# Chunk 0: eight small tables loaded whole and looked up by one-hot matmuls, with fields reordered, warm-up matmuls added and schedule tables redrawn

A Trainium2 kernel in raw Bass, reviewed for correctness before it was run.

## The reference

~~~python
import numpy as np
import jax
import jax.numpy as jnp
def _softmax(x, axis=-1):
    return jax.nn.softmax(x, axis=axis)
def _gelu(x):
    return jax.nn.gelu(x, approximate=True)
def _silu(x):
    return jax.nn.silu(x)
def _sigmoid(x):
    return jax.nn.sigmoid(x)
def _layernorm(x, axis=-1, eps=1e-05):
    m = jnp.mean(x, axis=axis, keepdims=True)
    v = jnp.var(x, axis=axis, keepdims=True)
    return (x - m) / jnp.sqrt(v + eps)
def _scatter_add(tgt, idx, src, axis=0):
    return tgt.at[idx].add(src)
def _segment_sum(src, seg, n):
    return jax.ops.segment_sum(src, seg, n)
kernel_name = 'mk_dlrm_tower_d1_rec_r8_cc7332'
def setup_inputs(seed: int=0):
    np.random.seed(seed)
    _w = jnp.asarray
    def _rec_inputs():
        import jax
        import jax.numpy as jnp
        _tk = jax.random.key(seed)
        dense_ctx = jax.random.normal(jax.random.fold_in(_tk, 190), (512, 16), jnp.float32)
        ids = jnp.stack([jax.random.randint(jax.random.fold_in(_tk, 200 + f), (512,), 0, v, jnp.int32) for f, v in enumerate([125000, 1000, 12500, 1000, 1250, 12500, 12500, 1000, 12500, 125000, 1250, 1250, 12500, 1250, 1000, 1000, 1250, 125000, 12500, 1000, 1000, 1250, 1250, 12500, 12500, 1250, 1000, 1000, 1000, 1000, 1250, 1000])], axis=1)
        tbl_0 = 0.05 * jax.random.normal(jax.random.fold_in(_tk, 500 + 0), (125000, 64), jnp.float32)
        tbl_1 = 0.05 * jax.random.normal(jax.random.fold_in(_tk, 500 + 1), (1000, 64), jnp.float32)
        tbl_2 = 0.05 * jax.random.normal(jax.random.fold_in(_tk, 500 + 2), (12500, 64), jnp.float32)
        tbl_3 = 0.05 * jax.random.normal(jax.random.fold_in(_tk, 500 + 3), (1000, 64), jnp.float32)
        tbl_4 = 0.05 * jax.random.normal(jax.random.fold_in(_tk, 500 + 4), (1250, 64), jnp.float32)
        tbl_5 = 0.05 * jax.random.normal(jax.random.fold_in(_tk, 500 + 5), (12500, 64), jnp.float32)
        tbl_6 = 0.05 * jax.random.normal(jax.random.fold_in(_tk, 500 + 6), (12500, 64), jnp.float32)
        tbl_7 = 0.05 * jax.random.normal(jax.random.fold_in(_tk, 500 + 7), (1000, 64), jnp.float32)
        tbl_8 = 0.05 * jax.random.normal(jax.random.fold_in(_tk, 500 + 8), (12500, 64), jnp.float32)
        tbl_9 = 0.05 * jax.random.normal(jax.random.fold_in(_tk, 500 + 9), (125000, 64), jnp.float32)
        tbl_10 = 0.05 * jax.random.normal(jax.random.fold_in(_tk, 500 + 10), (1250, 64), jnp.float32)
        tbl_11 = 0.05 * jax.random.normal(jax.random.fold_in(_tk, 500 + 11), (1250, 64), jnp.float32)
        tbl_12 = 0.05 * jax.random.normal(jax.random.fold_in(_tk, 500 + 12), (12500, 64), jnp.float32)
        tbl_13 = 0.05 * jax.random.normal(jax.random.fold_in(_tk, 500 + 13), (1250, 64), jnp.float32)
        tbl_14 = 0.05 * jax.random.normal(jax.random.fold_in(_tk, 500 + 14), (1000, 64), jnp.float32)
        tbl_15 = 0.05 * jax.random.normal(jax.random.fold_in(_tk, 500 + 15), (1000, 64), jnp.float32)
        tbl_16 = 0.05 * jax.random.normal(jax.random.fold_in(_tk, 500 + 16), (1250, 64), jnp.float32)
        tbl_17 = 0.05 * jax.random.normal(jax.random.fold_in(_tk, 500 + 17), (125000, 64), jnp.float32)
        tbl_18 = 0.05 * jax.random.normal(jax.random.fold_in(_tk, 500 + 18), (12500, 64), jnp.float32)
        tbl_19 = 0.05 * jax.random.normal(jax.random.fold_in(_tk, 500 + 19), (1000, 64), jnp.float32)
        tbl_20 = 0.05 * jax.random.normal(jax.random.fold_in(_tk, 500 + 20), (1000, 64), jnp.float32)
        tbl_21 = 0.05 * jax.random.normal(jax.random.fold_in(_tk, 500 + 21), (1250, 64), jnp.float32)
        tbl_22 = 0.05 * jax.random.normal(jax.random.fold_in(_tk, 500 + 22), (1250, 64), jnp.float32)
        tbl_23 = 0.05 * jax.random.normal(jax.random.fold_in(_tk, 500 + 23), (12500, 64), jnp.float32)
        tbl_24 = 0.05 * jax.random.normal(jax.random.fold_in(_tk, 500 + 24), (12500, 64), jnp.float32)
        tbl_25 = 0.05 * jax.random.normal(jax.random.fold_in(_tk, 500 + 25), (1250, 64), jnp.float32)
        tbl_26 = 0.05 * jax.random.normal(jax.random.fold_in(_tk, 500 + 26), (1000, 64), jnp.float32)
        tbl_27 = 0.05 * jax.random.normal(jax.random.fold_in(_tk, 500 + 27), (1000, 64), jnp.float32)
        tbl_28 = 0.05 * jax.random.normal(jax.random.fold_in(_tk, 500 + 28), (1000, 64), jnp.float32)
        tbl_29 = 0.05 * jax.random.normal(jax.random.fold_in(_tk, 500 + 29), (1000, 64), jnp.float32)
        tbl_30 = 0.05 * jax.random.normal(jax.random.fold_in(_tk, 500 + 30), (1250, 64), jnp.float32)
        tbl_31 = 0.05 * jax.random.normal(jax.random.fold_in(_tk, 500 + 31), (1000, 64), jnp.float32)
        _rk = jax.random.fold_in(_tk, 7)
        W_top1 = 0.0441942 * jax.random.normal(jax.random.fold_in(_tk, 801), (512, 512), jnp.float32)
        W_top2 = 0.0441942 * jax.random.normal(jax.random.fold_in(_tk, 802), (512, 256), jnp.float32)
        W_top3 = 0.0625 * jax.random.normal(jax.random.fold_in(_tk, 803), (256, 1), jnp.float32)
        b_top1 = jnp.zeros((512,), jnp.float32)
        b_top2 = jnp.zeros((256,), jnp.float32)
        return (dense_ctx, ids, tbl_0, tbl_1, tbl_2, tbl_3, tbl_4, tbl_5, tbl_6, tbl_7, tbl_8, tbl_9, tbl_10, tbl_11, tbl_12, tbl_13, tbl_14, tbl_15, tbl_16, tbl_17, tbl_18, tbl_19, tbl_20, tbl_21, tbl_22, tbl_23, tbl_24, tbl_25, tbl_26, tbl_27, tbl_28, tbl_29, tbl_30, tbl_31, W_top1, b_top1, W_top2, b_top2, W_top3)
    dense_ctx, ids, tbl_0, tbl_1, tbl_2, tbl_3, tbl_4, tbl_5, tbl_6, tbl_7, tbl_8, tbl_9, tbl_10, tbl_11, tbl_12, tbl_13, tbl_14, tbl_15, tbl_16, tbl_17, tbl_18, tbl_19, tbl_20, tbl_21, tbl_22, tbl_23, tbl_24, tbl_25, tbl_26, tbl_27, tbl_28, tbl_29, tbl_30, tbl_31, W_top1, b_top1, W_top2, b_top2, W_top3 = _rec_inputs()
    def _L0_rec_setup():
        import jax, jax.numpy as jnp
        import numpy as np
        FIELDS = 32
        EMBED = 64
        BATCH = 1024
        PAIR = FIELDS * (FIELDS - 1) // 2
        def _pair_ids(fields):
            pairs = np.array([(i, j) for i in range(fields - 1) for j in range(i + 1, fields)], dtype=np.int32)
            return (jnp.asarray(pairs[:, 0]), jnp.asarray(pairs[:, 1]))
        key = jax.random.key(seed)
        k1, k2 = jax.random.split(key)
        inputs = jax.random.normal(k1, (BATCH, FIELDS, EMBED), dtype=jnp.float32)
        w = 0.05 * jax.random.normal(k2, (PAIR, EMBED, EMBED), dtype=jnp.float32)
        return {'inputs': inputs, 'w': w}
    _L0_rec_all = _L0_rec_setup()
    _L0_rec_in = {k: v for k, v in _L0_rec_all.items() if k in ('w',)}
    del _L0_rec_all
    return {'dense_ctx': dense_ctx, 'ids': ids, 'tbl_0': tbl_0, 'tbl_1': tbl_1, 'tbl_2': tbl_2, 'tbl_3': tbl_3, 'tbl_4': tbl_4, 'tbl_5': tbl_5, 'tbl_6': tbl_6, 'tbl_7': tbl_7, 'tbl_8': tbl_8, 'tbl_9': tbl_9, 'tbl_10': tbl_10, 'tbl_11': tbl_11, 'tbl_12': tbl_12, 'tbl_13': tbl_13, 'tbl_14': tbl_14, 'tbl_15': tbl_15, 'tbl_16': tbl_16, 'tbl_17': tbl_17, 'tbl_18': tbl_18, 'tbl_19': tbl_19, 'tbl_20': tbl_20, 'tbl_21': tbl_21, 'tbl_22': tbl_22, 'tbl_23': tbl_23, 'tbl_24': tbl_24, 'tbl_25': tbl_25, 'tbl_26': tbl_26, 'tbl_27': tbl_27, 'tbl_28': tbl_28, 'tbl_29': tbl_29, 'tbl_30': tbl_30, 'tbl_31': tbl_31, 'W_top1': W_top1, 'b_top1': b_top1, 'W_top2': W_top2, 'b_top2': b_top2, 'W_top3': W_top3, 'L0_rec_w': _L0_rec_in['w']}
def reference(dense_ctx, ids, tbl_0, tbl_1, tbl_2, tbl_3, tbl_4, tbl_5, tbl_6, tbl_7, tbl_8, tbl_9, tbl_10, tbl_11, tbl_12, tbl_13, tbl_14, tbl_15, tbl_16, tbl_17, tbl_18, tbl_19, tbl_20, tbl_21, tbl_22, tbl_23, tbl_24, tbl_25, tbl_26, tbl_27, tbl_28, tbl_29, tbl_30, tbl_31, W_top1, b_top1, W_top2, b_top2, W_top3, L0_rec_w):
    import jax
    import jax.numpy as jnp
    def _L0_rec_ref(inputs, w):
        import jax, jax.numpy as jnp
        import numpy as np
        FIELDS = 32
        EMBED = 64
        BATCH = 1024
        PAIR = FIELDS * (FIELDS - 1) // 2
        def _pair_ids(fields):
            pairs = np.array([(i, j) for i in range(fields - 1) for j in range(i + 1, fields)], dtype=np.int32)
            return (jnp.asarray(pairs[:, 0]), jnp.asarray(pairs[:, 1]))
        ids_x, ids_y = _pair_ids(FIELDS)
        p = inputs[:, ids_x, :]
        q = inputs[:, ids_y, :]
        pw = jnp.einsum('bpi,pij->bpj', p, w)
        out = jnp.einsum('bpj,bpj->bp', pw, q)
        return out
    e = jnp.stack([tbl_0[ids[:, 0]], tbl_1[ids[:, 1]], tbl_2[ids[:, 2]], tbl_3[ids[:, 3]], tbl_4[ids[:, 4]], tbl_5[ids[:, 5]], tbl_6[ids[:, 6]], tbl_7[ids[:, 7]], tbl_8[ids[:, 8]], tbl_9[ids[:, 9]], tbl_10[ids[:, 10]], tbl_11[ids[:, 11]], tbl_12[ids[:, 12]], tbl_13[ids[:, 13]], tbl_14[ids[:, 14]], tbl_15[ids[:, 15]], tbl_16[ids[:, 16]], tbl_17[ids[:, 17]], tbl_18[ids[:, 18]], tbl_19[ids[:, 19]], tbl_20[ids[:, 20]], tbl_21[ids[:, 21]], tbl_22[ids[:, 22]], tbl_23[ids[:, 23]], tbl_24[ids[:, 24]], tbl_25[ids[:, 25]], tbl_26[ids[:, 26]], tbl_27[ids[:, 27]], tbl_28[ids[:, 28]], tbl_29[ids[:, 29]], tbl_30[ids[:, 30]], tbl_31[ids[:, 31]]], axis=1)
    z = _L0_rec_ref(e, L0_rec_w)
    z = z.reshape(z.shape[0], -1)
    h = jnp.concatenate([z, dense_ctx], axis=1)
    h = jnp.maximum(h @ W_top1 + b_top1, 0.0)
    h = jnp.maximum(h @ W_top2 + b_top2, 0.0)
    y = h @ W_top3
    return y
_drawn_inputs = setup_inputs
def setup_inputs(seed=0):
    import zlib
    import numpy as np
    out = dict(_drawn_inputs(seed))
    spreads = {'b_top1': (0.0, 0.1), 'b_top2': (0.0, 0.1)}
    factors = {'tbl_0': 6.385,
     'tbl_1': 6.276,
     'tbl_2': 6.088,
     'tbl_3': 6.251,
     'tbl_4': 4.962,
     'tbl_5': 6.122,
     'tbl_6': 5.944,
     'tbl_7': 5.289,
     'tbl_8': 5.962,
     'tbl_9': 5.735,
     'tbl_10': 6.242,
     'tbl_11': 5.129,
     'tbl_12': 5.207,
     'tbl_13': 5.271,
     'tbl_14': 5.662,
     'tbl_15': 5.547,
     'tbl_16': 5.424,
     'tbl_17': 6.175,
     'tbl_18': 5.146,
     'tbl_19': 5.368,
     'tbl_20': 5.792,
     'tbl_21': 5.583,
     'tbl_22': 5.76,
     'tbl_23': 6.19,
     'tbl_24': 6.027,
     'tbl_25': 5.515,
     'tbl_26': 5.587,
     'tbl_27': 6.062,
     'tbl_28': 5.813,
     'tbl_29': 5.884,
     'tbl_30': 5.893,
     'tbl_31': 5.97}
    for name, (base, spread) in spreads.items():
        noise = np.random.default_rng([zlib.crc32(name.encode()), seed]).standard_normal(out[name].shape)
        drawn = base * np.exp(spread * noise) if base else spread * noise
        out[name] = jnp.asarray(drawn.astype(out[name].dtype))
    for name, factor in factors.items():
        out[name] = (out[name] * factor).astype(out[name].dtype)
    return out
~~~

## The kernel before

This version passed the check below.

~~~python
from contextlib import ExitStack
import numpy as np
import concourse.bass as bass
from concourse import mybir
F32 = mybir.dt.float32
I32 = mybir.dt.int32
U32 = mybir.dt.uint32
ALU = mybir.AluOpType
ACT = mybir.ActivationFunctionType
AXIS = mybir.AxisListType
P = 128
FIELDS = 32
EMB = 64
BATCH = 512
BCH = BATCH // P
DENSE = 16
BH = P // 2
H1, H2 = 512, 256
N1, N2 = H1 // P, H2 // P
KP = FIELDS // 2
UNITS = []
for _j in range(KP // 4):
    UNITS += [("four", _k, 4 * _m) for _k in range(4 * _j, 4 * _j + 4) for _m in range(_j)]
    UNITS += [("a", 4 * _j + 3, 4 * _j), ("b", 4 * _j + 3, 4 * _j)]
NU = len(UNITS)
NS = BCH * NU
TURNED = [2, 3, 5, 9, 10, 11, 12, 13, 18, 19, 20, 21, 22, 26, 28, 29]
SUMMED = [u for u in range(NU) if u not in TURNED]
NT, NA = len(TURNED), len(SUMMED)
ZCH = 4
ZA = 2
Z_ORDER = [z for z in range(ZCH) if z >= ZA] + list(range(ZA))
assert NU == 32 and NT == 16 and all(UNITS[u][0] == "four" for u in TURNED)
assert ZCH * P == FIELDS * (FIELDS - 1) // 2 + DENSE
TURN_AT = [[2, 3, 7, 9, 10, 11, 12, 16, 17, 18, 20, 21, 22, 29, 30, 31], [5, 6, 7, 10, 11, 12, 13, 15, 18, 20, 22, 23, 25, 26, 29, 31], [2, 3, 7, 8, 9, 10, 11, 14, 17, 18, 23, 26, 27, 29, 30, 31], [0, 5, 6, 10, 11, 12, 13, 14, 15, 16, 17, 18, 19, 20, 24, 26]]
ORDER = []
for _c in range(BCH):
    _b, _a = iter(TURNED), iter(SUMMED)
    ORDER += [next(_b) if _i in TURN_AT[_c] else next(_a) for _i in range(NU)]
STEP = {(_t // NU, _u): _t for _t, _u in enumerate(ORDER)}
ROWS = [[('act', 4), ('act', 7), ('dve', 7), ('dve', 9), ('act', 12), ('act', 15), ('dve', 17), ('dve', 26), ('act', 16), ('dve', 33), ('act', 20), ('act', 27), ('act', 29), ('act', 30), ('act', 35), ('act', 36)], [('act', 40), ('dve', 39), ('act', 43), ('dve', 45), ('dve', 52), ('act', 44), ('act', 50), ('act', 51), ('act', 56), ('dve', 56), ('act', 57), ('dve', 66), ('act', 61), ('dve', 69), ('act', 64), ('act', 64)], [('act', 72), ('act', 75), ('dve', 71), ('dve', 73), ('act', 75), ('act', 78), ('act', 80), ('act', 81), ('pool', 28), ('dve', 89), ('pool', 30), ('act', 94), ('act', 95), ('dve', 98), ('act', 100), ('dve', 100)], [('pool', None), ('act', 106), ('pool', None), ('act', 107), ('act', 111), ('pool', None), ('pool', None), ('dve', 112), ('pool', None), ('pool', None), ('dve', 119), ('pool', None), ('act', 121), ('dve', 123), ('act', 125), ('pool', None)]]
Z_LAST = 31
def step_a(a):
    return STEP[a // NA, SUMMED[a % NA]]
def step_b(b):
    return STEP[b // NT, TURNED[b % NT]]
def row_summer(b):
    return ROWS[b // NT][b % NT][0]
def rows_done(b, engine):
    return sum(row_summer(v) == engine for v in range(b + 1))
STREAMS_B = ((0, 3, 1, 0), (3, 0, 2, 3))
def slot_of(u, bank, slot):
    kind, k, m = UNITS[u]
    if kind == "four":
        return k, m + slot, False
    if kind == "a":
        return m + (slot + 3) % 4, m + slot, False
    x, y = STREAMS_B[bank][slot], bank + slot // 2 + slot % 2
    return m + x, m + y, x == y
def z_row(u, bank, slot, r):
    if u in TURNED:
        b = TURNED.index(u)
        return (ZA + b // 8) * P + b % 8 * 16 + 8 * bank + 2 * slot + r
    return slot % 2 * P + 32 * (2 * bank + slot // 2) + 2 * SUMMED.index(u) + r
UR = 3
PR = 9
RB = 10
EC = 2
WU = 4
W_AT_ONCE = 2
XN = [1, 4, 4, 4]
GROUPS = [(c, k, XN[c]) for c in range(BCH) for k in range(0, KP, XN[c])]
NG = len(GROUPS)
X_AT = [[-1, -1, -1, -1, 1, 2, 3, 4, 6, 7, 10, 12, 15, 16, 19, 24], [28, 33, 39, 48], [60, 61, 71, 74], [91, 92, 98, 109]]
MLP_AT = [(7, 15, 27, 37, 54), (8, 9, 34, 38, 45), (14, 15, 19, 23, 27)]
X_STEPS = [at for of_chunk in X_AT for at in of_chunk]
USERS = [((c + 1) * NU + at, what, c) for c in range(BCH - 1) for what, at in zip(("l1a", "l1b", "l2", "l3"), MLP_AT[c][1:])]
USERS += [((BCH - 1) * NU + Z_LAST, "z", BCH - 1)] + [(NS, what, BCH - 1) for what in ("l1a", "l2", "l3")]
USERS.sort(key=lambda v: (v[0], v[2]))
PLACE = {v[1:]: i for i, v in enumerate(USERS)}
TURNS = {t: [] for t in range(-1, NS)}
for _g, _t in enumerate(X_STEPS):
    TURNS[_t].append(("x", _g))
for _c in range(BCH - 1):
    TURNS[(_c + 1) * NU + MLP_AT[_c][0]].append(("z", _c))
for _t, _what, _c in USERS:
    if _t < NS:
        TURNS[_t].append((_what, _c))
FILLS = []
for _t in range(-1, NS):
    FILLS += [("u", _t)] if _t >= 0 else []
    FILLS += [v for v in TURNS[_t] if v[0] == "x" or v[0] == "z" and v[1] < BCH - 1]
FILL = {v: i for i, v in enumerate(FILLS)}
NF = len(FILLS)
GROUP_OF = {(c, k + i): g for g, (c, k, n) in enumerate(GROUPS) for i in range(n)}
SUMS_AT = ((3, 10, 11, 18, 20, 22, 28), (1, 6, 7, 11, 21, 22, 24, 25), (1, 7, 15, 19, 26), (0, 1, 10, 27, 31))
SUMS_LATE = 2
SUMS, _a = {}, 0
for _t in range(NS):
    if _t % NU in SUMS_AT[_t // NU]:
        SUMS[_t] = [a for a in range(_a, BCH * NA) if step_a(a) <= _t - SUMS_LATE and a // NA == _a // NA]
        _a += len(SUMS[_t])
SUMS[NS] = list(range(_a, BCH * NA))
Z_LATE = [2, 1, 1, 116]
Z_OUT = [Z_LATE[c] + min(t for t in SUMS if (c + 1) * NA - 1 in SUMS[t]) for c in range(BCH - 1)]
def dlrm_tower(nc, tables, ids, w, dense, w1, b1, w2, b2, w3, ident, out):
    with ExitStack() as ctx:
        def sb(name, shape, dt=F32):
            return ctx.enter_context(nc.sbuf_tensor(name, shape, dt))
        def ps(name, shape):
            return ctx.enter_context(nc.psum_tensor(name, shape, F32))
        def sem(name):
            return ctx.enter_context(nc.semaphore(name))
        idx = sb("idx", [P, BCH, FIELDS], I32)
        identity = sb("identity", [P, P])
        emb = sb("emb", [P, EC, FIELDS, EMB])
        eT = sb("eT", [P, EC, KP, P])
        ws = sb("ws", [P, NU, 4, P])
        prod = sb("prod", [P, PR, 2, 4, P])
        turned = sb("turned", [P, RB, 2 * 4 * 2, EMB])
        zB = sb("zB", [P, 2, NT * 16])
        select = sb("select", [P, 64])
        zT = sb("zT", [P, ZCH, BATCH])
        w1s = sb("w1s", [P, ZCH, H1])
        w2s = sb("w2s", [P, N1, H2])
        w3s = sb("w3s", [P, N2])
        b1s = sb("b1s", [P, N1])
        b2s = sb("b2s", [P, N2])
        h1 = sb("h1", [P, N1, P])
        h2 = sb("h2", [P, N2, P])
        y = sb("y", [1, BATCH])
        pu = ps("pu", [P, UR, 2, 4, P])
        pt = ps("pt", [P, 4, P])
        pz = ps("pz", [P, ZA, P])
        s_idx = sem("idx_in")
        s_ident = sem("identity_in")
        s_emb = [sem(f"emb_in{i}") for i in range(BCH * KP)]
        s_w = [sem(f"w_in{i}") for i in range(NU // WU)]
        s_dense = sem("dense_in")
        s_mlp = sem("mlp_in")
        zeroed = sem("select_zeroed")
        selected = sem("select_ready")
        xt_ready = sem("transposed")
        zt_ready = sem("z_transposed")
        pt_read = sem("pt_read")
        xt_read = sem("xt_read")
        zt_read = sem("zt_read")
        rows_act = sem("rows_by_scalar")
        rows_dve = sem("rows_by_vector")
        halved = sem("halved_by_gpsimd")
        rows_pool = sem("rows_by_gpsimd")
        u_ready = sem("u_ready")
        mult_done = sem("mult_done")
        sum_done = sem("sum_done")
        z_out = sem("z_in_sbuf")
        h1_ready = sem("h1_ready")
        h1_dve = sem("h1_by_vector")
        h2_ready = sem("h2_ready")
        h2_dve = sem("h2_by_vector")
        y_ready = sem("y_ready")
        stored = sem("stored")
        block = ctx.enter_context(nc.Block())
        last = BCH - 1
        def cols(c):
            return slice(c * P, (c + 1) * P)
        def by_vector(c, n, of):
            return c == last and n >= of // 2
        def l1_out(c, n):
            if c < last or n == 0:
                return pt[:, n, :]
            return pu[:, (NF + 1) % UR, 0, 0, :] if n == 1 else pu[:, NF % UR, n - 2, 0, :]
        def l2_out(c, n):
            return pu[:, (NF + 1) % UR, 1, 0, :] if by_vector(c, n, N2) else pt[:, n, :]
        def turned_over(fill, n):
            return pu[:, FILL[fill] % UR, :, 0:(n + 1) // 2, :].rearrange("p h s b -> p h (s b)")[:, :, 0:n * BH] \
                .rearrange("p h (i b) -> p i h b", b=BH)
        def slot_free(engine, fill):
            if FILL[fill] >= UR:
                what, v = FILLS[FILL[fill] - UR]
                if what == "u":
                    engine.wait_ge(mult_done, v + 1)
                elif what == "x":
                    engine.wait_ge(xt_read, v + 1)
                else:
                    engine.wait_ge(zt_read, v + 1)
        @block.sync
        def _(sp):
            sp.dma_start(idx[:], ids).then_inc(s_idx, 16)
            sp.dma_start(identity[:], ident).then_inc(s_ident, 16)
            for g in range(NU // WU):
                if g >= W_AT_ONCE:
                    sp.wait_ge(s_emb[2 * (g - W_AT_ONCE) + 1], 16 * 2)
                sp.dma_start(ws[:, g * WU:(g + 1) * WU, :, :].rearrange("p u s i -> p (u s i)"),
                             w[:, g * WU:(g + 1) * WU, :, :].rearrange("p u s i -> p (u s i)")).then_inc(s_w[g], 16)
            sp.wait_ge(s_emb[KP - 1], 16 * 2)
            sp.dma_start(zT[:, 0:ZA, :], dense).then_inc(s_dense, 16)
            sp.dma_start(w1s[:], w1).then_inc(s_mlp, 16)
            sp.dma_start(w2s[:], w2).then_inc(s_mlp, 16)
            sp.dma_start(w3s[:], w3).then_inc(s_mlp, 16)
            sp.dma_start(b1s[:], b1).then_inc(s_mlp, 16)
            sp.dma_start(b2s[:], b2).then_inc(s_mlp, 16)
            sp.wait_ge(pt_read, len(USERS))
            sp.dma_start(out, y[:]).then_inc(stored, 16)
            sp.wait_ge(stored, 16)
        @block.gpsimd
        def _(pool):
            def row_sums(b):
                pool.wait_ge(mult_done, step_b(b) + 1)
                if b >= 2 * NT:
                    pool.wait_ge(zt_ready, b // NT - 1)
                halves = rows_done(b - 1, "pool") * 5
                t = turned[:, b % RB, :, :]
                for i in range(5):
                    n = EMB >> i + 1
                    if i:
                        pool.wait_ge(halved, halves + i)
                    nc.gpsimd.tensor_tensor(t[:, :, 0:n], t[:, :, 0:n], t[:, :, n:2 * n], ALU.add).then_inc(halved, 1)
                pool.wait_ge(halved, halves + 5)
                z = zB[:, b // NT % 2, b % NT * 16:b % NT * 16 + 16]
                nc.gpsimd.tensor_tensor(z, t[:, :, 0], t[:, :, 1], ALU.add).then_inc(rows_pool, 1)
            pool.wait_ge(s_idx, 16)
            for c in range(BCH):
                for x in range(FIELDS):
                    if c:
                        pool.wait_ge(u_ready, (c - 1) * NU + x + 1)
                    if c >= EC and x == 0:
                        pool.wait_ge(mult_done, (c - EC + 1) * NU)
                    nc.gpsimd.indirect_dma_start(
                        out=emb[:, c % EC, x, :], out_offset=None, in_=tables[x],
                        in_offset=bass.IndirectOffsetOnAxis(ap=idx[:, c, x:x + 1].bitcast(U32), axis=0),
                    ).then_inc(s_emb[c * KP + x // 2], 16)
                    for b in range((c - 1) * NT, c * NT):
                        if c and ROWS[b // NT][b % NT] == ("pool", x):
                            row_sums(b)
            for b in range(last * NT, BCH * NT):
                if row_summer(b) == "pool":
                    row_sums(b)
        @block.scalar
        def _(act):
            def copy_x(g):
                c, k, n = GROUPS[g]
                act.wait_ge(xt_ready, g + 1)
                if c >= EC:
                    act.wait_ge(mult_done, (c - EC + 1) * NU)
                nc.scalar.copy(eT[:, c % EC, k:k + n, :].rearrange("p i (h b) -> p i h b", h=2),
                               turned_over(("x", g), n)).then_inc(xt_read, 1)
            def row_sums(b, half):
                act.wait_ge(mult_done, step_b(b) + 1)
                if b >= 2 * NT:
                    act.wait_ge(zt_ready, b // NT - 1)
                for v in range(8 * half, 8 * half + 8):
                    t = turned[:, b % RB, v, :]
                    i = nc.scalar.activation(t, t, ACT.Copy, accum_out=zB[:, b // NT % 2, b % NT * 16 + v:b % NT * 16 + v + 1])
                if half:
                    i.then_inc(rows_act, 1)
            def copy_z(c):
                act.wait_ge(zt_ready, c + 1)
                if c < last:
                    nc.scalar.copy(zT[:, ZA:ZCH, cols(c)].rearrange("p i (h b) -> p i h b", h=2),
                                   turned_over(("z", c), ZCH - ZA)).then_inc(zt_read, 1)
                else:
                    nc.scalar.copy(zT[:, ZA:ZCH, cols(c)], pt[:, 0:ZCH - ZA, :]).then_inc(pt_read, 1)
            def layer1(c, half):
                act.wait_ge(h1_ready, 2 * c + half + 1)
                act.wait_ge(s_mlp, 16 * 5)
                if c:
                    act.wait_ge(h2_ready, c)
                for n in range(2 * half, 2 * half + 2):
                    i = nc.scalar.activation(h1[:, n, :], l1_out(c, n), ACT.Relu, bias=b1s[:, n:n + 1])
                i.then_inc(pt_read, 1)
            def layer2(c):
                act.wait_ge(h2_ready, c + 1)
                if c:
                    act.wait_ge(y_ready, c)
                for n in range(N2):
                    if not by_vector(c, n, N2):
                        i = nc.scalar.activation(h2[:, n, :], l2_out(c, n), ACT.Relu, bias=b2s[:, n:n + 1])
                i.then_inc(pt_read, 1)
            def layer3(c):
                act.wait_ge(y_ready, c + 1)
                nc.scalar.copy(y[:, cols(c)], pt[0:1, 0, :]).then_inc(pt_read, 1)
            def through_pt(what, v):
                if what == "x":
                    copy_x(v)
                elif what == "z":
                    copy_z(v)
                elif what == "l1a":
                    layer1(v, 0)
                elif what == "l1b":
                    layer1(v, 1)
                elif what == "l2":
                    layer2(v)
                else:
                    layer3(v)
            for t in range(-1, NS):
                for user in TURNS.get(t, ()):
                    through_pt(*user)
                for b in range(BCH * NT):
                    for half in range(2):
                        if row_summer(b) == "act" and t == min(ROWS[b // NT][b % NT][1], NS - NU + Z_LAST - 1):
                            row_sums(b, half)
            layer1(last, 0)
            layer2(last)
            layer3(last)
        @block.vector
        def _(dve):
            nc.vector.memset(select[:], 0.0).then_inc(zeroed, 1)
            dve.wait_ge(zeroed, 1)
            nc.vector.memset(select[0:EMB, 30:31], 1.0).then_inc(selected, 1)
            nc.vector.memset(select[EMB:P, 31:32], 1.0).then_inc(selected, 1)
            def multiply(t):
                c, i = t // NU, ORDER[t]
                kind, k, m = UNITS[i]
                u = pu[:, FILL["u", t] % UR, :, :, :]
                dve.wait_ge(u_ready, t + 1)
                if i in TURNED:
                    b = c * NT + TURNED.index(i)
                    if b >= RB:
                        dve.wait_ge(rows_act, rows_done(b - RB, "act"))
                        dve.wait_ge(rows_dve, rows_done(b - RB, "dve"))
                        if rows_done(b - RB, "pool"):
                            dve.wait_ge(rows_pool, rows_done(b - RB, "pool"))
                    for f in range(m, m + 4):
                        dve.wait_ge(s_emb[c * KP + f], 16 * 2)
                    e = emb[:, c % EC:c % EC + 1, 2 * m:2 * m + 8, :].rearrange("p o f i -> p o (f i)").broadcast_to([P, 2, 4 * P])
                    nc.vector.tensor_tensor(turned[:, b % RB, :, :].rearrange("p (x f) i -> p x (f i)", x=2),
                                            u.rearrange("p x s i -> p x (s i)"), e, ALU.mult).then_inc(mult_done, 1)
                    return
                a = c * NA + SUMMED.index(i)
                p = prod[:, a % PR, :, :, :]
                dve.wait_ge(xt_read, GROUP_OF[c, k] + 1)
                if a >= PR:
                    dve.wait_ge(sum_done, a - PR + 1)
                if kind == "b":
                    e = eT[:, c % EC, m, :]
                    e = bass.AP(e.tensor, e.offset, [e.ap[0], [P, 2], [P, 2], [1, 2 * P]])
                    nc.vector.tensor_tensor(p.rearrange("p x (h s) b -> p x h (s b)", h=2),
                                            u.rearrange("p x (h s) b -> p x h (s b)", h=2), e, ALU.mult).then_inc(mult_done, 1)
                else:
                    e = eT[:, c % EC:c % EC + 1, m:m + 4, :].rearrange("p o s b -> p o (s b)").broadcast_to([P, 2, 4 * P])
                    nc.vector.tensor_tensor(p.rearrange("p x s b -> p x (s b)"), u.rearrange("p x s b -> p x (s b)"), e,
                                            ALU.mult).then_inc(mult_done, 1)
            def row_sums(b):
                dve.wait_ge(mult_done, step_b(b) + 1)
                if b >= 2 * NT:
                    dve.wait_ge(zt_ready, b // NT - 1)
                nc.vector.tensor_reduce(zB[:, b // NT % 2, b % NT * 16:b % NT * 16 + 16], turned[:, b % RB, :, :],
                                        axis=AXIS.X, op=ALU.add).then_inc(rows_dve, 1)
            def z_rows(c):
                dve.wait_ge(s_dense, 16)
                dve.wait_ge(sum_done, (c + 1) * NA)
                nc.vector.tensor_tensor(zT[:, 0:ZA, cols(c)], pz[:], zT[:, 0:ZA, cols(c)], ALU.add).then_inc(z_out, 1)
            for t in range(NS):
                multiply(t)
                for b in range(BCH * NT):
                    if ROWS[b // NT][b % NT] == ("dve", t):
                        row_sums(b)
                if t in Z_OUT:
                    z_rows(Z_OUT.index(t))
            z_rows(last)
            dve.wait_ge(h1_ready, 2 * BCH)
            for n in range(N1 // 2, N1):
                nc.vector.tensor_scalar(h1[:, n, :], l1_out(last, n), b1s[:, n:n + 1], 0.0, ALU.add,
                                        ALU.max).then_inc(h1_dve, 1)
            dve.wait_ge(h2_ready, BCH)
            for n in range(N2 // 2, N2):
                nc.vector.tensor_scalar(h2[:, n, :], l2_out(last, n), b2s[:, n:n + 1], 0.0, ALU.add,
                                        ALU.max).then_inc(h2_dve, 1)
        @block.tensor
        def _(pe):
            def pt_free(what, v):
                if PLACE[what, v]:
                    pe.wait_ge(pt_read, PLACE[what, v])
            def transpose_x(g):
                c, k, n = GROUPS[g]
                slot_free(pe, ("x", g))
                to = turned_over(("x", g), n)
                for i in range(n):
                    pe.wait_ge(s_emb[c * KP + k + i], 16 * 2)
                    for h in range(2):
                        rows = slice(BH * h, BH * (h + 1))
                        mm = nc.tensor.transpose(to[:, i, h, :], emb[rows, c % EC, 2 * (k + i):2 * (k + i) + 2, :]
                                                 .rearrange("p f e -> p (f e)"), identity[rows, rows])
                mm.then_inc(xt_ready, 1)
            def transpose_z(c):
                if c < last:
                    slot_free(pe, ("z", c))
                else:
                    pt_free("z", c)
                pe.wait_ge(rows_act, rows_done(c * NT + NT - 1, "act"))
                pe.wait_ge(rows_dve, rows_done(c * NT + NT - 1, "dve"))
                if rows_done(c * NT + NT - 1, "pool"):
                    pe.wait_ge(rows_pool, rows_done(c * NT + NT - 1, "pool"))
                for i in range(ZCH - ZA):
                    if c == last:
                        mm = nc.tensor.transpose(pt[:, i, :], zB[:, c % 2, i * P:(i + 1) * P], identity[:])
                        continue
                    to = turned_over(("z", c), ZCH - ZA)
                    for h in range(2):
                        rows = slice(BH * h, BH * (h + 1))
                        mm = nc.tensor.transpose(to[:, i, h, :], zB[rows, c % 2, i * P:(i + 1) * P], identity[rows, rows])
                mm.then_inc(zt_ready, 1)
            def products(t):
                c, u = t // NU, ORDER[t]
                if c == 0:
                    pe.wait_ge(s_w[u // WU], 16)
                pe.wait_ge(xt_read, GROUP_OF[c, UNITS[u][1]] + 1)
                slot_free(pe, ("u", t))
                if u in TURNED:
                    for bank in range(2):
                        rows = slice(EMB * bank, EMB * (bank + 1))
                        i = nc.tensor.matmul(pu[:, FILL["u", t] % UR, bank, :, :], eT[rows, c % EC, UNITS[u][1], :], ws[rows, u, :, :],
                                             start=True, stop=True)
                    i.then_inc(u_ready, 1)
                    return
                for slot in range(4):
                    for bank in range(2):
                        k = slot_of(u, bank, slot)[0]
                        rows = slice(EMB * bank, EMB * (bank + 1))
                        i = nc.tensor.matmul(pu[:, FILL["u", t] % UR, bank, slot, :], ws[rows, u, slot, :], eT[rows, c % EC, k, :],
                                             start=True, stop=True)
                i.then_inc(u_ready, 1)
            def sums(a):
                c, i = divmod(a, NA)
                pe.wait_ge(mult_done, step_a(a) + 1)
                if i == 0 and c:
                    pe.wait_ge(z_out, c)
                for turn in range(2):
                    for bank in range(2):
                        g = 2 * bank + turn
                        mm = nc.tensor.matmul(pz[32 * g:32 * g + 32, :, :], select[:, 30 - 2 * i:62 - 2 * i],
                                              prod[:, a % PR, bank, 2 * turn:2 * turn + 2, :], start=(i == 0), stop=(i == NA - 1))
                mm.then_inc(sum_done, 1)
            def layer1(c, ns, zs):
                for n in ns:
                    for z in zs:
                        i = nc.tensor.matmul(l1_out(c, n), w1s[:, z, n * P:(n + 1) * P], zT[:, z, cols(c)],
                                             start=(z == Z_ORDER[0]), stop=(z == Z_ORDER[-1]))
                    if z == Z_ORDER[-1] and n % 2:
                        i.then_inc(h1_ready, 1)
            def layer2(c):
                for n in range(N2):
                    for i in range(N1):
                        if by_vector(c, i, N1):
                            pe.wait_ge(h1_dve, i - 1)
                        else:
                            pe.wait_ge(pt_read, PLACE["l1a" if i < 2 else "l1b", c] + 1)
                        mm = nc.tensor.matmul(l2_out(c, n), w2s[:, i, n * P:(n + 1) * P], h1[:, i, :],
                                              start=(i == 0), stop=(i == N1 - 1))
                mm.then_inc(h2_ready, 1)
            def layer3(c):
                for i in range(N2):
                    if by_vector(c, i, N2):
                        pe.wait_ge(h2_dve, i)
                    else:
                        pe.wait_ge(pt_read, PLACE["l2", c] + 1)
                    mm = nc.tensor.matmul(pt[0:1, 0, :], w3s[:, i:i + 1], h2[:, i, :], start=(i == 0), stop=(i == N2 - 1))
                mm.then_inc(y_ready, 1)
            def through_pt(what, v):
                if what == "x":
                    transpose_x(v)
                elif what == "z":
                    transpose_z(v)
                elif what == "l1a":
                    pt_free("l1a", v)
                    pe.wait_ge(s_mlp, 16 * 5)
                    pe.wait_ge(z_out, v + 1)
                    pe.wait_ge(zt_read, v + 1)
                    layer1(v, (0, 1), Z_ORDER)
                elif what == "l1b":
                    pt_free("l1b", v)
                    layer1(v, (2, 3), Z_ORDER)
                elif what == "l2":
                    pt_free("l2", v)
                    layer2(v)
                else:
                    pt_free("l3", v)
                    layer3(v)
            pe.wait_ge(s_ident, 16)
            pe.wait_ge(selected, 2)
            for user in TURNS[-1]:
                through_pt(*user)
            for t in range(NS):
                products(t)
                for user in TURNS[t]:
                    through_pt(*user)
                for a in SUMS.get(t, ()):
                    sums(a)
            pt_free("l1a", last)
            pe.wait_ge(mult_done, NS - 1)
            layer1(last, (0, 2, 3, 1), Z_ORDER[:ZCH - ZA])
            for a in SUMS[NS]:
                sums(a)
            pe.wait_ge(z_out, BCH)
            layer1(last, range(N1), Z_ORDER[ZCH - ZA:])
            through_pt("l2", last)
            through_pt("l3", last)
def kernel(**inputs):
    import concourse.bacc as bacc
    from concourse.bass_utils import run_bass_kernel_spmd
    w = np.asarray(inputs["L0_rec_w"])
    pair = {}
    for i in range(FIELDS - 1):
        for j in range(i + 1, FIELDS):
            pair[i, j] = len(pair)
    w_blocks = np.zeros((2, EMB, NU, 4, 2, EMB), np.float32)
    rows = np.zeros(ZCH * P, np.int64)
    dense_rows = []
    for u in range(NU):
        for slot in range(4):
            for bank in range(2):
                k, m, same = slot_of(u, bank, slot)
                for r in range(2):
                    row = z_row(u, bank, slot, r)
                    if same and r == bank:
                        rows[row] = len(pair) + len(dense_rows)
                        dense_rows.append(row)
                        continue
                    x, y = 2 * k + bank, 2 * m + r
                    block = w[pair[min(x, y), max(x, y)]]
                    w_blocks[bank, :, u, slot, r, :] = block if x < y else block.T
                    rows[row] = pair[min(x, y), max(x, y)]
    w1 = np.asarray(inputs["W_top1"])[rows].reshape(ZCH, P, H1).transpose(1, 0, 2)
    dense = np.zeros((ZA * P, BATCH), np.float32)
    dense[dense_rows] = np.asarray(inputs["dense_ctx"]).T
    dense = dense.reshape(ZA, P, BATCH).transpose(1, 0, 2)
    arrays = {
        "ids": np.asarray(inputs["ids"]).reshape(BCH, P, FIELDS).transpose(1, 0, 2),
        "w": w_blocks.reshape(P, NU, 4, P),
        "dense": dense,
        "w1": w1,
        "b1": np.asarray(inputs["b_top1"]).reshape(N1, P).T,
        "w2": np.asarray(inputs["W_top2"]).reshape(N1, P, H2).transpose(1, 0, 2),
        "b2": np.asarray(inputs["b_top2"]).reshape(N2, P).T,
        "w3": np.asarray(inputs["W_top3"]).reshape(N2, P).T,
        "ident": np.eye(P, dtype=np.float32),
    }
    for f in range(FIELDS):
        arrays[f"tbl_{f}"] = np.asarray(inputs[f"tbl_{f}"])
    arrays = {f"in_{k}": np.ascontiguousarray(v) for k, v in arrays.items()}
    nc = bacc.Bacc("TRN2", target_bir_lowering=False, num_devices=1)
    aps = {k[3:]: nc.dram_tensor(k, v.shape, mybir.dt.from_np(v.dtype), kind="ExternalInput").ap()
           for k, v in arrays.items()}
    out = nc.dram_tensor("out_y", (BATCH, 1), F32, kind="ExternalOutput").ap()
    dlrm_tower(nc, [aps[f"tbl_{f}"] for f in range(FIELDS)], aps["ids"], aps["w"], aps["dense"],
               aps["w1"], aps["b1"], aps["w2"], aps["b2"], aps["w3"], aps["ident"],
               out.rearrange("b o -> o b"))
    r = run_bass_kernel_spmd(nc, [arrays], core_ids=[0])
    return r.results[0]["out_y"]
~~~

## The change

For the first batch chunk, eight 1000-row tables are no longer gathered row by row through GpSimd. They are loaded whole by plain DMAs into parts of `turned` that are still idle. VectorE builds one-hot columns in idle `prod` slots, and TensorE multiplies table by one-hot, which gives the already transposed embeddings for `eT`. Fields are reordered so that the eight sit at positions 8 to 15, the pair weights follow that order, a few warm-up matmuls run first, and the unit order and step tables are retuned for the earlier start.

~~~diff
--- before.py
+++ after.py
@@ -17,29 +17,39 @@
 BH = P // 2
 H1, H2 = 512, 256
 N1, N2 = H1 // P, H2 // P
 KP = FIELDS // 2
+HOT_FIELDS = (1, 3, 7, 14, 15, 19, 20, 26)
+HOT_ROWS = 1000
+HP, HJ = 125, 8
+assert HP * HJ == HOT_ROWS
+HOT = range(8, 16)
+_REST = [f for f in range(FIELDS) if f not in HOT_FIELDS]
+FIELD_AT = _REST[:8] + list(HOT_FIELDS) + _REST[8:]
+def is_hot(c, k):
+    return c == 0 and 2 * k in HOT
 UNITS = []
 for _j in range(KP // 4):
     UNITS += [("four", _k, 4 * _m) for _k in range(4 * _j, 4 * _j + 4) for _m in range(_j)]
     UNITS += [("a", 4 * _j + 3, 4 * _j), ("b", 4 * _j + 3, 4 * _j)]
 NU = len(UNITS)
 NS = BCH * NU
-TURNED = [2, 3, 5, 9, 10, 11, 12, 13, 18, 19, 20, 21, 22, 26, 28, 29]
+TURNED = [2, 3, 4, 5, 8, 10, 12, 14, 18, 20, 21, 23, 24, 26, 27, 29]
 SUMMED = [u for u in range(NU) if u not in TURNED]
 NT, NA = len(TURNED), len(SUMMED)
 ZCH = 4
 ZA = 2
 Z_ORDER = [z for z in range(ZCH) if z >= ZA] + list(range(ZA))
 assert NU == 32 and NT == 16 and all(UNITS[u][0] == "four" for u in TURNED)
+assert all(2 * (UNITS[u][2] + i) not in HOT for u in TURNED for i in range(4))
 assert ZCH * P == FIELDS * (FIELDS - 1) // 2 + DENSE
-TURN_AT = [[2, 3, 7, 9, 10, 11, 12, 16, 17, 18, 20, 21, 22, 29, 30, 31], [5, 6, 7, 10, 11, 12, 13, 15, 18, 20, 22, 23, 25, 26, 29, 31], [2, 3, 7, 8, 9, 10, 11, 14, 17, 18, 23, 26, 27, 29, 30, 31], [0, 5, 6, 10, 11, 12, 13, 14, 15, 16, 17, 18, 19, 20, 24, 26]]
+TURN_AT = [[0, 2, 4, 6, 8, 9, 10, 13, 14, 17, 19, 21, 24, 27, 30, 31], [4, 5, 6, 7, 11, 14, 16, 17, 18, 20, 21, 22, 25, 29, 30, 31], [2, 6, 7, 9, 12, 13, 15, 17, 18, 19, 21, 22, 23, 25, 26, 30], [1, 4, 5, 6, 9, 10, 11, 14, 18, 19, 20, 22, 23, 25, 26, 27]]
 ORDER = []
 for _c in range(BCH):
     _b, _a = iter(TURNED), iter(SUMMED)
     ORDER += [next(_b) if _i in TURN_AT[_c] else next(_a) for _i in range(NU)]
 STEP = {(_t // NU, _u): _t for _t, _u in enumerate(ORDER)}
-ROWS = [[('act', 4), ('act', 7), ('dve', 7), ('dve', 9), ('act', 12), ('act', 15), ('dve', 17), ('dve', 26), ('act', 16), ('dve', 33), ('act', 20), ('act', 27), ('act', 29), ('act', 30), ('act', 35), ('act', 36)], [('act', 40), ('dve', 39), ('act', 43), ('dve', 45), ('dve', 52), ('act', 44), ('act', 50), ('act', 51), ('act', 56), ('dve', 56), ('act', 57), ('dve', 66), ('act', 61), ('dve', 69), ('act', 64), ('act', 64)], [('act', 72), ('act', 75), ('dve', 71), ('dve', 73), ('act', 75), ('act', 78), ('act', 80), ('act', 81), ('pool', 28), ('dve', 89), ('pool', 30), ('act', 94), ('act', 95), ('dve', 98), ('act', 100), ('dve', 100)], [('pool', None), ('act', 106), ('pool', None), ('act', 107), ('act', 111), ('pool', None), ('pool', None), ('dve', 112), ('pool', None), ('pool', None), ('dve', 119), ('pool', None), ('act', 121), ('dve', 123), ('act', 125), ('pool', None)]]
+ROWS = [[('act', 0), ('act', 5), ('act', 8), ('act', 11), ('act', 14), ('act', 18), ('dve', 17), ('act', 21), ('act', 26), ('act', 28), ('act', 28), ('dve', 27), ('act', 33), ('act', 34), ('dve', 31), ('act', 42)], [('act', 44), ('act', 46), ('act', 47), ('act', 53), ('dve', 50), ('act', 54), ('dve', 53), ('act', 55), ('act', 57), ('act', 63), ('dve', 55), ('dve', 59), ('act', 67), ('act', 70), ('dve', 68), ('act', 72)], [('act', 75), ('act', 79), ('dve', 71), ('pool', 7), ('dve', 80), ('act', 84), ('act', 85), ('dve', 85), ('act', 86), ('pool', 20), ('act', 92), ('act', 97), ('dve', 89), ('dve', 93), ('act', 99), ('dve', 96)], [('pool', None), ('pool', None), ('act', 103), ('act', 109), ('pool', None), ('dve', 110), ('act', 114), ('pool', None), ('act', 115), ('act', 118), ('pool', None), ('act', 119), ('pool', None), ('dve', 122), ('pool', None), ('dve', 123)]]
 Z_LAST = 31
 def step_a(a):
     return STEP[a // NA, SUMMED[a % NA]]
 def step_b(b):
@@ -67,13 +77,17 @@
 RB = 10
 EC = 2
 WU = 4
 W_AT_ONCE = 2
+W_BEHIND = (1, 3, 8, 9, 10, 11)
 XN = [1, 4, 4, 4]
-GROUPS = [(c, k, XN[c]) for c in range(BCH) for k in range(0, KP, XN[c])]
+FIRST = (4, 5, 0, 1, 6, 7, 2, 3)
+assert XN[0] == 1
+GROUPS = [(0, k, 1) for k in FIRST + tuple(range(8, KP))]
+GROUPS += [(c, k, XN[c]) for c in range(1, BCH) for k in range(0, KP, XN[c])]
 NG = len(GROUPS)
-X_AT = [[-1, -1, -1, -1, 1, 2, 3, 4, 6, 7, 10, 12, 15, 16, 19, 24], [28, 33, 39, 48], [60, 61, 71, 74], [91, 92, 98, 109]]
-MLP_AT = [(7, 15, 27, 37, 54), (8, 9, 34, 38, 45), (14, 15, 19, 23, 27)]
+X_AT = [[-1, -1, -1, -1, -1, -1, -1, -1, 0, 5, 7, 9, 11, 13, 17, 20], [27, 31, 38, 45], [54, 63, 67, 80], [83, 93, 103, 109]]
+MLP_AT = [(14, 19, 26, 39, 51), (13, 16, 22, 29, 36), (10, 13, 17, 21, 25)]
 X_STEPS = [at for of_chunk in X_AT for at in of_chunk]
 USERS = [((c + 1) * NU + at, what, c) for c in range(BCH - 1) for what, at in zip(("l1a", "l1b", "l2", "l3"), MLP_AT[c][1:])]
 USERS += [((BCH - 1) * NU + Z_LAST, "z", BCH - 1)] + [(NS, what, BCH - 1) for what in ("l1a", "l2", "l3")]
 USERS.sort(key=lambda v: (v[0], v[2]))
@@ -92,26 +106,28 @@
     FILLS += [v for v in TURNS[_t] if v[0] == "x" or v[0] == "z" and v[1] < BCH - 1]
 FILL = {v: i for i, v in enumerate(FILLS)}
 NF = len(FILLS)
 GROUP_OF = {(c, k + i): g for g, (c, k, n) in enumerate(GROUPS) for i in range(n)}
-SUMS_AT = ((3, 10, 11, 18, 20, 22, 28), (1, 6, 7, 11, 21, 22, 24, 25), (1, 7, 15, 19, 26), (0, 1, 10, 27, 31))
+WARM = 5
+SUMS_AT = ((5, 7, 9, 10, 17, 20, 23, 27, 31), (0, 5, 6, 12, 22, 30), (3, 10, 13, 26), (1, 7, 10, 13, 27, 31))
 SUMS_LATE = 2
 SUMS, _a = {}, 0
 for _t in range(NS):
     if _t % NU in SUMS_AT[_t // NU]:
         SUMS[_t] = [a for a in range(_a, BCH * NA) if step_a(a) <= _t - SUMS_LATE and a // NA == _a // NA]
         _a += len(SUMS[_t])
 SUMS[NS] = list(range(_a, BCH * NA))
-Z_LATE = [2, 1, 1, 116]
+Z_LATE = [3, 1, 4, 291]
 Z_OUT = [Z_LATE[c] + min(t for t in SUMS if (c + 1) * NA - 1 in SUMS[t]) for c in range(BCH - 1)]
-def dlrm_tower(nc, tables, ids, w, dense, w1, b1, w2, b2, w3, ident, out):
+def dlrm_tower(nc, tables, ids, hot_ids, hot_rows, w, dense, w1, b1, w2, b2, w3, ident, out):
     with ExitStack() as ctx:
         def sb(name, shape, dt=F32):
             return ctx.enter_context(nc.sbuf_tensor(name, shape, dt))
         def ps(name, shape):
             return ctx.enter_context(nc.psum_tensor(name, shape, F32))
         def sem(name):
             return ctx.enter_context(nc.semaphore(name))
+        rows_at = sb("rows_at", [P, HJ], I32)
         idx = sb("idx", [P, BCH, FIELDS], I32)
         identity = sb("identity", [P, P])
         emb = sb("emb", [P, EC, FIELDS, EMB])
         eT = sb("eT", [P, EC, KP, P])
@@ -134,8 +150,12 @@
         pz = ps("pz", [P, ZA, P])
         s_idx = sem("idx_in")
         s_ident = sem("identity_in")
         s_emb = [sem(f"emb_in{i}") for i in range(BCH * KP)]
+        s_hot_ids = sem("hot_ids_in")
+        s_hot_rows = sem("hot_rows_in")
+        s_hot = [sem(f"hot_tables_in{i}") for i in range(len(HOT) // 2)]
+        ones_ready = sem("ones_ready")
         s_w = [sem(f"w_in{i}") for i in range(NU // WU)]
         s_dense = sem("dense_in")
         s_mlp = sem("mlp_in")
         zeroed = sem("select_zeroed")
@@ -173,8 +193,16 @@
             return pu[:, (NF + 1) % UR, 1, 0, :] if by_vector(c, n, N2) else pt[:, n, :]
         def turned_over(fill, n):
             return pu[:, FILL[fill] % UR, :, 0:(n + 1) // 2, :].rearrange("p h s b -> p h (s b)")[:, :, 0:n * BH] \
                 .rearrange("p h (i b) -> p i h b", b=BH)
+        def hot_table(i):
+            return turned[0:HP, 6 + i // 2, 8 * (i % 2):8 * (i % 2) + HJ, :]
+        def hot_columns(i):
+            return prod[0:HP, 5 + i % 4, :, :, :].rearrange("p x s b -> p (x s b)")
+        def hot_list():
+            return prod[0:HP, 4, :, :, :].rearrange("p x s b -> p (x s b)").bitcast(I32)
+        def hot_group(i):
+            return GROUP_OF[0, HOT[i] // 2]
         def slot_free(engine, fill):
             if FILL[fill] >= UR:
                 what, v = FILLS[FILL[fill] - UR]
                 if what == "u":
@@ -185,12 +213,17 @@
                     engine.wait_ge(zt_read, v + 1)
         @block.sync
         def _(sp):
             sp.dma_start(idx[:], ids).then_inc(s_idx, 16)
-            sp.dma_start(identity[:], ident).then_inc(s_ident, 16)
+            sp.dma_start(hot_list(), hot_ids.broadcast_to([HP, len(HOT) * P])).then_inc(s_hot_ids, 16)
+            sp.dma_start(rows_at[0:HP, :], hot_rows).then_inc(s_hot_rows, 16)
+            for i, x in enumerate(HOT):
+                sp.dma_start(hot_table(i), tables[x].rearrange("(p j) e -> p j e", j=HJ)).then_inc(s_hot[i // 2], 16)
+                if i == 3:
+                    sp.dma_start(identity[:], ident).then_inc(s_ident, 16)
             for g in range(NU // WU):
                 if g >= W_AT_ONCE:
-                    sp.wait_ge(s_emb[2 * (g - W_AT_ONCE) + 1], 16 * 2)
+                    sp.wait_ge(s_emb[W_BEHIND[g - W_AT_ONCE]], 16 * 2)
                 sp.dma_start(ws[:, g * WU:(g + 1) * WU, :, :].rearrange("p u s i -> p (u s i)"),
                              w[:, g * WU:(g + 1) * WU, :, :].rearrange("p u s i -> p (u s i)")).then_inc(s_w[g], 16)
             sp.wait_ge(s_emb[KP - 1], 16 * 2)
             sp.dma_start(zT[:, 0:ZA, :], dense).then_inc(s_dense, 16)
@@ -220,8 +253,10 @@
                 nc.gpsimd.tensor_tensor(z, t[:, :, 0], t[:, :, 1], ALU.add).then_inc(rows_pool, 1)
             pool.wait_ge(s_idx, 16)
             for c in range(BCH):
                 for x in range(FIELDS):
+                    if is_hot(c, x // 2):
+                        continue
                     if c:
                         pool.wait_ge(u_ready, (c - 1) * NU + x + 1)
                     if c >= EC and x == 0:
                         pool.wait_ge(mult_done, (c - EC + 1) * NU)
@@ -241,8 +276,11 @@
                 c, k, n = GROUPS[g]
                 act.wait_ge(xt_ready, g + 1)
                 if c >= EC:
                     act.wait_ge(mult_done, (c - EC + 1) * NU)
+                if is_hot(c, k):
+                    nc.scalar.copy(eT[:, c % EC, k, :], pu[:, FILL["x", g] % UR, 0, 0, :]).then_inc(xt_read, 1)
+                    return
                 nc.scalar.copy(eT[:, c % EC, k:k + n, :].rearrange("p i (h b) -> p i h b", h=2),
                                turned_over(("x", g), n)).then_inc(xt_read, 1)
             def row_sums(b, half):
                 act.wait_ge(mult_done, step_b(b) + 1)
@@ -349,8 +387,19 @@
             def z_rows(c):
                 dve.wait_ge(s_dense, 16)
                 dve.wait_ge(sum_done, (c + 1) * NA)
                 nc.vector.tensor_tensor(zT[:, 0:ZA, cols(c)], pz[:], zT[:, 0:ZA, cols(c)], ALU.add).then_inc(z_out, 1)
+            dve.wait_ge(s_hot_ids, 16)
+            dve.wait_ge(s_hot_rows, 16)
+            for i in range(len(HOT)):
+                if i >= 4:
+                    dve.wait_ge(xt_ready, hot_group(i - 4) + 1)
+                at = rows_at[0:HP, :]
+                nc.vector.tensor_tensor(hot_columns(i).rearrange("p (j b) -> p j b", j=HJ),
+                                        bass.AP(hot_list().tensor, hot_list()[:, i * P:(i + 1) * P].offset,
+                                                [hot_list().ap[0], [0, HJ], [1, P]]),
+                                        bass.AP(at.tensor, at.offset, [at.ap[0], [1, HJ], [0, P]]),
+                                        ALU.is_equal).then_inc(ones_ready, 1)
             for t in range(NS):
                 multiply(t)
                 for b in range(BCH * NT):
                     if ROWS[b // NT][b % NT] == ("dve", t):
@@ -373,9 +422,21 @@
                     pe.wait_ge(pt_read, PLACE[what, v])
             def transpose_x(g):
                 c, k, n = GROUPS[g]
                 slot_free(pe, ("x", g))
+                if is_hot(c, k):
+                    i = 2 * k - HOT[0]
+                    pe.wait_ge(ones_ready, i + 2)
+                    pe.wait_ge(s_hot[i // 2], 16 * 2)
+                    for j in range(HJ):
+                        for h in range(2):
+                            mm = nc.tensor.matmul(pu[EMB * h:EMB * (h + 1), FILL["x", g] % UR, 0, 0, :], hot_table(i + h)[:, j, :],
+                                                  hot_columns(i + h)[:, j * P:(j + 1) * P], start=(j == 0), stop=(j == HJ - 1))
+                    mm.then_inc(xt_ready, 1)
+                    return
                 to = turned_over(("x", g), n)
+                if g == GROUP_OF[0, 0]:
+                    pe.wait_ge(s_ident, 16)
                 for i in range(n):
                     pe.wait_ge(s_emb[c * KP + k + i], 16 * 2)
                     for h in range(2):
                         rows = slice(BH * h, BH * (h + 1))
@@ -475,10 +536,12 @@
                     layer2(v)
                 else:
                     pt_free("l3", v)
                     layer3(v)
-            pe.wait_ge(s_ident, 16)
             pe.wait_ge(selected, 2)
+            four = bass.AP(select[:].tensor, select[:].offset, [select[:].ap[0], [0, 4], [1, 64]])
+            for _ in range(WARM):
+                nc.tensor.matmul(pt[0:64, 0:2, :], select[:], four, start=True, stop=True)
             for user in TURNS[-1]:
                 through_pt(*user)
             for t in range(NS):
                 products(t)
@@ -515,18 +578,20 @@
                     if same and r == bank:
                         rows[row] = len(pair) + len(dense_rows)
                         dense_rows.append(row)
                         continue
-                    x, y = 2 * k + bank, 2 * m + r
+                    x, y = FIELD_AT[2 * k + bank], FIELD_AT[2 * m + r]
                     block = w[pair[min(x, y), max(x, y)]]
                     w_blocks[bank, :, u, slot, r, :] = block if x < y else block.T
                     rows[row] = pair[min(x, y), max(x, y)]
     w1 = np.asarray(inputs["W_top1"])[rows].reshape(ZCH, P, H1).transpose(1, 0, 2)
     dense = np.zeros((ZA * P, BATCH), np.float32)
     dense[dense_rows] = np.asarray(inputs["dense_ctx"]).T
     dense = dense.reshape(ZA, P, BATCH).transpose(1, 0, 2)
     arrays = {
-        "ids": np.asarray(inputs["ids"]).reshape(BCH, P, FIELDS).transpose(1, 0, 2),
+        "hot_ids": np.asarray(inputs["ids"])[:P, list(HOT_FIELDS)].T.reshape(1, len(HOT) * P),
+        "hot_rows": np.arange(HOT_ROWS, dtype=np.int32).reshape(HP, HJ),
+        "ids": np.asarray(inputs["ids"])[:, FIELD_AT].reshape(BCH, P, FIELDS).transpose(1, 0, 2),
         "w": w_blocks.reshape(P, NU, 4, P),
         "dense": dense,
         "w1": w1,
         "b1": np.asarray(inputs["b_top1"]).reshape(N1, P).T,
@@ -541,9 +606,9 @@
     nc = bacc.Bacc("TRN2", target_bir_lowering=False, num_devices=1)
     aps = {k[3:]: nc.dram_tensor(k, v.shape, mybir.dt.from_np(v.dtype), kind="ExternalInput").ap()
            for k, v in arrays.items()}
     out = nc.dram_tensor("out_y", (BATCH, 1), F32, kind="ExternalOutput").ap()
-    dlrm_tower(nc, [aps[f"tbl_{f}"] for f in range(FIELDS)], aps["ids"], aps["w"], aps["dense"],
+    dlrm_tower(nc, [aps[f"tbl_{f}"] for f in FIELD_AT], aps["ids"], aps["hot_ids"], aps["hot_rows"], aps["w"], aps["dense"],
                aps["w1"], aps["b1"], aps["w2"], aps["b2"], aps["w3"], aps["ident"],
                out.rearrange("b o -> o b"))
     r = run_bass_kernel_spmd(nc, [arrays], core_ids=[0])
     return r.results[0]["out_y"]
~~~

## The check

The check is the build for the chip, then a run in the instruction-level simulator with its race detector on. The run must end, and the outputs must be finite and agree with the reference within bounds. The ways it can end:

A. it passes
B. a data race: two accesses to the same memory (SBUF, PSUM or DRAM) that nothing orders, a PSUM bank conflict among them
C. a semaphore race: a wait that different increments can meet, or an increment or clear that is not ordered with a wait and can change what the wait sees
D. deadlock or hang: instructions wait on each other for ever, whether the build finds the cycle, the simulator stops, or the run times out
E. NaN or inf turns up in an output or on the way
F. wrong values: finite, but they differ from the reference by more than the check allows
G. a read of memory that was never written or still holds another tile's data, or an access out of bounds
H. the build refuses the kernel: no space, an operand or instruction that the hardware rules do not allow, or a check of the builder such as low-precision accumulation
I. the chip stops the program with an error

## The review, before the run

**Borrowed `turned` slots.** `hot_table(i)` occupies slots 6 to 9. PE waits `s_hot[i // 2]` for 16*2, the full count of two DMAs. The first multiplies into these slots are b=6..9 at steps 10, 13, 14 and 17, for units with k=10, 11, 12 and 12. Their products wait `xt_read` ≥ 11 or more, while the hot groups are 0, 1, 4 and 5. So matmul, copy, `xt_read`, `u_ready` and multiply form a real chain. Early row sums touch only slots 0 to 5. Safe.

**Borrowed `prod` slots.** The id list is in slot 4 and the one-hots are in 5 to 8. Slot reuse for i≥4 waits `xt_ready` ≥ 1, 1, 2, 2, which covers the matmuls that read each slot. PE waits `ones_ready` ≥ 2, 4, 6, 8. Multiplies a=4..8 come at steps 11, 12, 15, 16 and 18, after all hot groups were copied. Safe.

**Unwritten `emb` positions 8..15 in chunk 0.** Turned units now have m of 0 or 8 only, so they read positions 0–7 and 16–23. `transpose_x` returns early for k=4..7. No wait names `s_emb[4..7]`, since `W_BEHIND` is 1, 3, 8–11. Safe.

**Group order (4,5,0,1,6,7,2,3).** A summed multiply waits only for its k's group but reads four pairs.
- Units 0 and 1 wait for group 7.
- Units 6 and 7 wait for group 5, by which time pairs 4–7 are all present.
- Summed "four" units have k≥8.
- Units 2–5, which would break this, are turned and wait on `s_emb` directly.

**PSUM.** The two hot accumulations share a bank but cover partitions 0–63 and 64–127. The Trainium skill's PSUM page makes groups in different quadrants independent, and `sums` already interleaves groups this way. All 128×128 values that ACT copies are written. Eight fills at step -1 over three slots wait on `xt_read`, with no cycle. The warm-up writes `pt`, whose next writer is also PE, and PE completes matmuls in order.

**Layout and values.** All eight fields have 1000 rows. `(p j) e` and `arange.reshape(125, 8)` agree. Ids are laid out by field for batch rows 0–127. The product is a selection with K=125, so the unwritten partitions 125–127 are not read. Integers below 1000 compare exactly in fp32. Weights, `ids` and `tables` all use `FIELD_AT`, and the transpose is chosen by true field order.

**Schedule.**
- Every row sum comes at or after its multiply, and ACT and DVE orders are monotone.
- Each `turned` reuse follows its row sum. For example, b=25 at step 52 after ACT 42, and b=53 at 106 after ACT 97.
- Sums for a=0..15 fall at 5, 7, 9, 17, 20, 23, 27 and 31. Some listed steps are empty, which is harmless.
- The last reuses, a=62 and 63 at steps 126 and 127, need sums from step 123, which need `mult_done` 121.
- `Z_OUT` is 34, 63 and 101, before the next chunk's first sums at 37, 67 and 103.
- z turns at 46, 77 and 106 follow the last rows of their chunks (42, 72, 99).
- `l1a` of chunk 1 at 80 precedes `l3` of chunk 0 at 83, but h1 is guarded by `h2_ready` and h2 by `y_ready`.
- Pool rows at x=7 and x=20 need multiplies 74 and 84. Chunk 3 transposes leave room for both.

**Space.** About 205 KB per partition is used of the roughly 208 KiB usable, and `rows_at` adds 32 bytes. PSUM is still eight banks.

**Least trust.** First, `bass.AP(hot_list().tensor, ...)` must keep the I32 type of the bitcast. Otherwise the ids are read as denormal floats and the one-hots are wrong. The type belongs to the tensor handle, and the code takes the handle from the bitcast view, so it should hold. Second, the warm-up matmul has output dims [2,128] against moving dims [4,64]. Both are 256 elements, but a strict shape check would refuse it.

A 81%, B 4%, C 1%, D 2%, E 1%, F 4%, G 1%, H 5%, I 1%.

Forecast: A.

## The result

The version passed the check. It also gave the right result on a Trainium2 chip.

## Which parts matter

Each of these was run through the same check:

- the change without its part at lines 245 to 378 (from `nc.scalar.copy(eT[:, c % EC, k:k + n, :].rearrange("p i (h b) -> p i h`) of the kernel before: deadlocked ("DeadlockException: Deadlock detected! / simulate(): machine quiescent with 29 timeline(s) still parked — deadlock: /   core 0 I-1516: parked on SemWait { wait: SyncWait { sync_type: semaphore, id: 194, ant_name: Some("u_ready"), wait_mode: sem_ge_imm, wait_value: Some(1), wait_reg: None }, receive_overhead_ns: 11 }")

## Why

**Skipped gathers need a complete substitute.** GpSimd drops the chunk 0 gathers of positions 8 to 15 (`if is_hot(c, x // 2):` / `continue`), so `s_emb[4]` to `s_emb[7]` are never raised for that chunk. The hot branch of `transpose_x` returns before `pe.wait_ge(s_emb[c * KP + k + i], 16 * 2)`.

The run with lines 245 to 378 left out removes the ScalarE branch, the VectorE one-hot loop, the TensorE branch and the restored identity wait together. By the code, TensorE then meets group 0 (k=4) in `TURNS[-1]`, before `products(0)`, and waits there for `s_emb[4]`. VectorE's first multiply and GpSimd's first chunk 1 gather both wait for `u_ready` ≥ 1, which only `products(0)` would raise. The message shows such a waiter, without naming its engine. That run shows these places are needed as a set; it does not test them singly.

**Other users of those semaphores.** A turned multiply waits `s_emb` for four pairs from m. Every unit in the new `TURNED` has m=0 or m=8, and an assert holds this. The old list held units with m=4, such as unit 9, which the assert refuses and which would otherwise have waited for ever. `W_BEHIND` names only pairs 1, 3, 8, 9, 10 and 11.

**Borrowed `turned` slots 6 to 9.** The first multiplies into them are b=6 to 9, at steps 10, 13, 14 and 17, with k=10, 11, 12 and 12. Their products wait `xt_read` ≥ 11 or more. The hot groups are 0, 1, 4 and 5, so their matmuls have been copied out by then.

**Borrowed `prod` slots.** One-hots i and i+4 share a slot. `dve.wait_ge(xt_ready, hot_group(i - 4) + 1)` holds the second until both matmul chains of the first pair have ended. The id list in slot 4 and the one-hots in slots 5 to 8 are overwritten by a=4 to 8 at steps 11 to 18. The first of these already waits `xt_read` ≥ 9. Slots 0 to 3 are written earlier, at steps 1 to 7, but the first of those multiplies already waits `xt_read` ≥ 8, which also covers the hot groups.

**Reordered groups.** A wait on one k's group must cover every pair the unit reads from `eT`. In `FIRST`, pair 3 comes last among pairs 0 to 3, and pair 7 last among 4 to 7. Units 0, 1, 6 and 7 are therefore covered. Units 2 to 5 (k=4 to 7, m=0) take pairs 0 to 3 from `emb`, because they are turned. Had one of them been summed, as unit 4 was before, its own group's wait would not have covered those pairs; the order would have rested on VectorE's earlier wait for unit 0 (`xt_read` ≥ 8).

**PSUM.** The two accumulations of a hot pair interleave in one bank, both with `start=(j == 0)`. They write partitions 0–63 and 64–127. The Trainium skill's page "PSUM — Partial Sum Buffer" says that `start` clears per bank and 32-partition quadrant, so neither clears the other. Two chains on partitions of one quadrant would not be safe.

**Moved identity wait.** The wait before the first user is gone. `if g == GROUP_OF[0, 0]:` restores it at group 2, the first real transpose after two hot groups. TensorE's program order covers every later one. A `FIRST` whose first cold pair was not 0 would read `identity` unguarded.

**Values.** `"(p j) e -> p j e"` and `reshape(HP, HJ)` give the same row number 8p+j. Each output sums one table entry times 1.0 and zeros. Ids below 1000 compare exactly in fp32. Weights, ids and table list all pass through `FIELD_AT`.

**Not settled.** No run varies the schedule tables, the warm-up matmuls, the group order or the slot choices. The slips above are read from the code and were not run. No timing is shown.

## On a chip

The version gave the right result on a Trainium2 chip, so for the shown result little is left open; the number of chip runs and their timing are not shown. The interleaved hot accumulations rest on clearing by quadrant, which the Trainium skill's PSUM page reports as measured on silicon. For the borrowed slots the code's semaphore waits, not timing, give the order.

## The review in hindsight

The forecast was right. The deciding step was following the borrowed memory to its next writer with numbers: "units with k=10, 11, 12 and 12. Their products wait `xt_read` ≥ 11 or more, while the hot groups are 0, 1, 4 and 5." The line "No wait names `s_emb[4..7]`" named the condition that the left-out run breaks, where TensorE's ordinary path would wait on `s_emb[4]`.

There is one real omission. The review never mentions that `pe.wait_ge(s_ident, 16)` was deleted before the first step and put back inside `transpose_x` under `if g == GROUP_OF[0, 0]:`. The move is sound only because pair 0 is the first cold pair in `FIRST`, and that needed a line. "Chunk 3 transposes leave room for both" was also asserted without numbers. It can be counted: the Pool row sum at x=7 needs multiply 74 and the one at x=20 needs multiply 84. The chunk 3 transposes that need later fields stand at steps 93, 103 and 109. The two doubts under "Least trust", the bitcast handle and the warm-up shapes, were fair and are answered by the pass.

## What to carry to other kernels

When a change drops some producers of a semaphore, list every wait on it, on every engine, and show that each is skipped or served by the new path; the run with the new path left out deadlocked. When idle buffers are borrowed at start-up, find the first ordinary writer of each slot and trace its waits back to the last borrowed read. When two accumulation chains that both use `start` interleave in one PSUM bank, check that they lie in different 32-partition quadrants.
